# A change to a kernel

A Trainium2 kernel in raw Bass. Each change is traced through the code before it is run; then its result is given, and at the end why.

## The inputs

From the reference program:

~~~python
kernel_name = 'mk_xattn_seq_d2_seqx_r4_96f1b7'
~~~

The reference program's inputs, by name, type and shape:

~~~text
x: float32 [8, 256, 256]
ctx_1024: float32 [8, 256, 256]
L0_xattn_mmha_wq: float32 [256, 256]
L0_xattn_mmha_wq_b: float32 [256]
L0_xattn_mmha_wk: float32 [256, 256]
L0_xattn_mmha_wk_b: float32 [256]
L0_xattn_mmha_wv: float32 [256, 256]
L0_xattn_mmha_wv_b: float32 [256]
L0_xattn_mmha_wo: float32 [256, 256]
L0_xattn_mmha_wo_b: float32 [256]
L0_xattn_mha_wq: float32 [256, 256]
L0_xattn_mha_wq_b: float32 [256]
L0_xattn_mha_wk: float32 [256, 256]
L0_xattn_mha_wk_b: float32 [256]
L0_xattn_mha_wv: float32 [256, 256]
L0_xattn_mha_wv_b: float32 [256]
L0_xattn_mha_wo: float32 [256, 256]
L0_xattn_mha_wo_b: float32 [256]
L0_xattn_ln1_g: float32 [256]
L0_xattn_ln1_b: float32 [256]
L0_xattn_ln2_g: float32 [256]
L0_xattn_ln2_b: float32 [256]
L0_xattn_ln3_g: float32 [256]
L0_xattn_ln3_b: float32 [256]
L0_xattn_ffn_w1: float32 [256, 1024]
L0_xattn_ffn_b1: float32 [1024]
L0_xattn_ffn_w2: float32 [1024, 256]
L0_xattn_ffn_b2: float32 [256]
L1_xattn_sa_wq: float32 [256, 256]
L1_xattn_sa_bq: float32 [256]
L1_xattn_sa_wk: float32 [256, 256]
L1_xattn_sa_bk: float32 [256]
L1_xattn_sa_wv: float32 [256, 256]
L1_xattn_sa_bv: float32 [256]
L1_xattn_sa_wo: float32 [256, 256]
L1_xattn_sa_bo: float32 [256]
L1_xattn_ca_wq: float32 [256, 256]
L1_xattn_ca_bq: float32 [256]
L1_xattn_ca_wk: float32 [256, 256]
L1_xattn_ca_bk: float32 [256]
L1_xattn_ca_wv: float32 [256, 256]
L1_xattn_ca_bv: float32 [256]
L1_xattn_ca_wo: float32 [256, 256]
L1_xattn_ca_bo: float32 [256]
L1_xattn_ln1_g: float32 [256]
L1_xattn_ln1_b: float32 [256]
L1_xattn_ln2_g: float32 [256]
L1_xattn_ln2_b: float32 [256]
L1_xattn_ln3_g: float32 [256]
L1_xattn_ln3_b: float32 [256]
L1_xattn_router_w: float32 [256, 8]
L1_xattn_router_b: float32 [8]
L1_xattn_e_w1: float32 [8, 256, 1024]
L1_xattn_e_b1: float32 [8, 1024]
L1_xattn_e_w2: float32 [8, 1024, 256]
L1_xattn_e_b2: float32 [8, 256]
~~~

## The kernel

This version passes the check below. Parts that the changes do not touch are left out, as marked.

~~~python
from contextlib import ExitStack
import numpy as np
import concourse.bass as bass
from concourse import mybir
F32 = mybir.dt.float32
F32R = mybir.dt.float32r
BF16 = mybir.dt.bfloat16
U32 = mybir.dt.uint32
I32 = mybir.dt.int32
ALU = mybir.AluOpType
ACT = mybir.ActivationFunctionType
AX_X = mybir.AxisListType.X
P = 128
B, S, D = 8, 256, 256
H, DK = 16, 16
FF, E = 1024, 8
TILES = S // P
KC = D // P
FC = FF // P
HPC = H // KC
CALLS = 4
NCALL = CALLS * B
ALL_TILES = B * TILES
EPS = 1e-5
SCALE = DK ** -0.5
MASKED = -1e30
GROUP = 256
GT = GROUP // P
TOP = 2
REGION = 2 * B * S
EXPERT_TILES = REGION // GROUP
SLOT_TILES = (TOP * B * S + E * (GROUP - 1)) // GROUP
assert SLOT_TILES % 2 == 1
PAIRS = SLOT_TILES // 2
PLACES = SLOT_TILES + 2
# ... lines 36 to 38 left out
ROW = D + 3
# ... lines 40 to 49 left out
PRE, POST = (0, 1, FFN), (3, FINAL)
# ... lines 51 to 55 left out
LAG = {"scalar": {"T": 0.1, "q": 1.4, "k": 1.7, "v": 2.0, "out_T": 0.1, "up": 1.4, "head": 0.6, "shift": 0.5, "final_T": 0.5, "out": 1.4, "scale": 2.4},
       "vector": {"max": 0.6, "q": 2.2, "k": 1.9, "shift": 2.8, "wo": 1.6, "down": 0.4, "turn": 0.7, "ln": 0, "apply": 3.6, "router": 0.6, "rank": 1.0},
       "gpsimd": {"mask": 0.6, "bias": 0.2, "ln": 0, "gain": 3.3, "q": 3.7, "k": 2.9, "scatter": 0},
       "sync": {"q": 5.2, "k": 5.8, "shift": 0.5, "store": 0.2, "fetch": 0.3, "context": 0.1}}
AT = {"shares": (68.5, 71.5, 74.0, 77.0), "fill": 79.0, "ln": -7.4, "T": -1.9, "q": 0.4, "k": -0.9, "v": 6.4, "bias": 11.7, "context": 8.3, "max": 14.8, "shift": 28.3, "head": 32.8, "weigh0": 43.7,
# ... lines 61 to 65 left out
def plan_norm(at, lane, stage):
    return [(at, kind, lane, stage) for kind in (("ln", "scale", "gain") if by_three(lane, stage) else ("ln", "apply"))]
def plan_call(n):
    c, lane = divmod(n, B)
    steps = [(AT[kind], kind, lane, c) for kind in ("T", "q", "k", "v", "bias", "shift", "turn", "out_T", "wo")]
# ... lines 71 to 82 left out
    elif c == CALLS - 1:
        steps += plan_norm(AT["final_ln"], lane, FINAL) + [(AT[kind], kind, lane, FINAL) for kind in ("final_T", "store", "router", "rank", "scatter")]
        steps += [(at, "share", lane, i) for i, at in enumerate(AT["shares"])]
# ... lines 86 to 95 left out
def count_steps():
    place, total = {}, {}
    for _, kind, lane, arg in STEPS:
# ... lines 99 to 102 left out
USES = {"T": 1, "q": 1, "k": 1, "v": 1, "shift": 1, "turn": 2, "out_T": 1, "wo": 1, "up": 1, "down": 1, "final_T": 1, "router": 1, "rank": 1}
def count_work():
    uses, n = {}, 0
    for _, kind, lane, arg in STEPS:
# ... lines 107 to 111 left out
def build(nc, t, out):
    with ExitStack() as ctx:
        def sb(name, shape, dt=F32):
            return ctx.enter_context(nc.sbuf_tensor(name, shape, dt))
# ... lines 116 to 120 left out
        w1, w2 = sb("w1", [P, KC, FF]), sb("w2", [P, FC, D])
        b1_expert = sb("b1_expert", [P, E, FC + 1])
        tile_expert = sb("tile_expert", [P, PLACES], I32)
        tile_source = sb("tile_source", [P, PLACES], I32)
        shared = (ident, minus_half, eps, w1, w2, b1_expert, tile_expert, tile_source)
        attention_part(nc, t, x_rows, slots_x, *shared)
        moe_part(nc, t, out, x_rows, slots_x, *shared)
def attention_part(nc, t, x_rows, slots_x, ident, minus_half, eps, w1, w2, b1_expert, tile_expert, tile_source):
    with ExitStack() as ctx:
        def sb(name, shape, dt=F32):
            return ctx.enter_context(nc.sbuf_tensor(name, shape, dt))
# ... lines 132 to 135 left out
        def sem(name):
            return ctx.enter_context(nc.semaphore(name))
        w_qk = ring(2, "w_qk", [P, 2, KC, D])
        w_vo = ring(2, "w_vo", [P, 2, KC, D])
        columns = sb("columns", [P, 3 * CALLS * KC + FC + 2 * len(PRE) * KC])
# ... lines 141 to 146 left out
        bq, bk, bv = ([of_columns(KC) for c in range(CALLS)] for _ in range(3))
        b1 = of_columns(FC)
        pre_gain, pre_shift = ({k: of_columns(KC) for k in PRE} for _ in range(2))
# ... lines 150 to 153 left out
        gain = {k: of_row(CALLS + 1 + i) for i, k in enumerate(POST)}
        shift = {k: of_row(CALLS + 1 + len(POST) + i) for i, k in enumerate(POST)}
# ... lines 156 to 174 left out
        before = sb("before", [P, P], BF16)
        ones = sb("ones", [P, P], BF16)
        logits = sb("logits", [P, TILES, E])
        index = sb("index", [P, TILES, E], U32)
        top = sb("top", [P, TILES, E])
        slot_of = sb("slot_of", [P, TOP, ALL_TILES], U32)
# ... lines 181 to 186 left out
        filler = sb("filler", [P, GT, ROW])
# ... lines 188 to 196 left out
        chosen = sb("chosen", [P, TOP, TILES, E])
        both = sb("both", [P, TILES * E], BF16)
# ... lines 199 to 209 left out
        hidden = sb("hidden", [P, FC, S])
        uses = ("main", FFN, FINAL)
        stats, mean_var, var_eps, rstd, offset = ({k: sb(f"{name}_{k}", [P, TILES] + more) for k in uses} for name, more in (("stats", [6]), ("mean_var", [2]), ("var_eps", []), ("rstd", []), ("offset", [])))
# ... lines 213 to 229 left out
        var_ready = sem("var_ready")
        rstd_ready = sem("rstd_ready")
        h_ready = sem("h_ready")
        scaled = sem("scaled")
        gained = sem("gained")
# ... lines 235 to 256 left out
        hidden_ready = sem("hidden_ready")
# ... lines 258 to 267 left out
        gate = sem("scatter_gate")
# ... lines 269 to 281 left out
        def run(step, lag):
            own = [(when + lag.get(kind, 0), kind, lane, arg) for when, kind, lane, arg in STEPS if kind in step]
            for _, kind, lane, arg in sorted(own, key=lambda one: one[0]):
                step[kind](lane, arg)
        def wait_norm(engine, lane, stage):
            if by_three(lane, stage):
                engine.wait_ge(gained, nth("gain", lane, stage))
# ... lines 289 to 295 left out
        def _(sp):
# ... lines 297 to 309 left out
            def fetch(lane, what):
                if what == "x":
                    load_x(lane)
                elif what == "rows":
                    sp.dma_start(row[:], t["row"].partition_broadcast(P)).then_inc(loaded_row, 16)
# ... lines 315 to 320 left out
                elif what == "router":
                    sp.dma_start(router_w[:], t["router_w"]).then_inc(loaded_router, 16)
                    sp.wait_ge(consts, 2)
                    sp.dma_start(slots_x[E * REGION:E * REGION + GROUP, :].rearrange("(p g) d -> p g d", g=GT), filler[:]).then_inc(filled_rows, 16)
                elif what == "expert":
                    sp.wait_ge(work_full, filled("down", B - 1, TILES - 1))
                    sp.dma_start(w1[:], t["expert_w1"][:, 0:KC, :]).then_inc(expert_loaded, 16)
                    sp.dma_start(w2[:], t["expert_w2"][:, 0:FC, :]).then_inc(expert_loaded, 16)
                    sp.dma_start(b1_expert[:, :, 0:FC], t["expert_b1"]).then_inc(expert_loaded, 16)
                else:
                    _, c = what
# ... lines 332 to 354 left out
            def stack_shift(lane, c):
                buf = (c * B + lane) % 3
                for i in range(SHIFT_PARTS):
                    sp.wait_ge(shift_T_ready[i], nth("shift", lane, c))
                    sp.dma_start(q_stack[buf][PRODUCT_ROWS + i:PRODUCT_ROWS + i + 1], neg_max_T[i][:]).then_inc(shift_stacked[buf], 16)
            def store(lane, _):
                wait_norm(sp, lane, FINAL)
                sp.dma_start(x_rows[0:P * ALL_TILES, :].rearrange("(p m) d -> p m d", p=P)[:, lane * TILES:(lane + 1) * TILES, :], x[lane]).then_inc(stored, 16)
            def fill(lane, _):
# ... lines 364 to 367 left out
                for e in range(E):
                    at = sp.value_load(free_slot[int(later)][0:1, e:e + 1], min_val=0, max_val=E * REGION - 3 * GROUP)
                    if later:
                        sp.dma_start(slots_x[bass.ds(at, GROUP), :].rearrange("(p g) d -> p g d", g=GT), filler[:]).then_inc(filled_rows, 16)
                    else:
                        sp.dma_start(slots_x[bass.ds(at + GROUP, 2 * GROUP), :].rearrange("(r p g) d -> p r g d", r=2, g=GT), filler[:].unsqueeze(1).to_broadcast([P, 2, GT, ROW])).then_inc(filled_rows, 16)
            run({"fetch": fetch, "context": next_context, "q": stack_q, "k": stack_k, "shift": stack_shift, "store": store, "fill": fill}, LAG["sync"])
# ... lines 375 to 379 left out
        def _(pool):
            pool.memset(ident[:], 0.0)
            pool.memset(minus_half[:], -0.5)
            pool.memset(eps[:], EPS)
# ... lines 384 to 386 left out
            pool.sem_inc(consts, 1)
            def inverse_root(lane, stage):
                k = use(stage)
                pool.wait_ge(var_ready, nth("ln", lane, stage))
                if lane > 0 and by_three(lane - 1, stage):
                    pool.wait_ge(scaled, nth("scale", lane - 1, stage))
                pool.tensor_tensor(var_eps[k][:], mean_var[k][:, :, 1], eps[:], ALU.add)
                pool.drain()
                if by_three(lane, stage):
                    pool.tensor_tensor(rstd[k][:], var_eps[k][:], minus_half[:], ALU.pow)
                    pool.drain()
                    pool.tensor_tensor(offset[k][:], mean_var[k][:, :, 0], rstd[k][:], ALU.mult)
                    pool.drain()
                    pool.tensor_tensor(offset[k][:], none[:], offset[k][:], ALU.subtract).then_inc(rstd_ready, 1)
                else:
                    pool.tensor_tensor(rstd[k][:], var_eps[k][:], minus_half[:], ALU.pow).then_inc(rstd_ready, 1)
            def gain_and_shift(lane, stage):
                pool.wait_ge(scaled, nth("scale", lane, stage))
                pool.sem_inc(gate, 1)
                pool.tensor_tensor(x[lane][:], x[lane][:], gain[stage].unsqueeze(1).to_broadcast([P, TILES, D]), ALU.mult)
                pool.drain()
                pool.tensor_tensor(x[lane][:], x[lane][:], shift[stage].unsqueeze(1).to_broadcast([P, TILES, D]), ALU.add).then_inc(gained, 1)
            def other_constants():
# ... lines 410 to 413 left out
                pool.iota(b1_expert[:, :, FC:FC + 1], pattern=[[1, E], [0, 1]], base=0, channel_multiplier=0, allow_small_or_imprecise_dtypes=True)
                for lane in range(B):
                    pool.iota(x_row[lane][:, :, TOKEN:TOKEN + 1].bitcast(U32), pattern=[[1, TILES], [0, 1]], base=lane * TILES, channel_multiplier=ALL_TILES)
# ... lines 417 to 424 left out
                pool.iota(filler[:, :, TOKEN:TOKEN + 1].bitcast(U32), pattern=[[1, GT], [0, 1]], base=P * ALL_TILES, channel_multiplier=GT)
# ... lines 426 to 428 left out
                pool.sem_inc(consts, 1)
            def add_bias(lane, stage):
# ... lines 431 to 433 left out
                pool.tensor_tensor(x[lane], x[lane], bo[stage].unsqueeze(1).to_broadcast([P, TILES, D]), ALU.add).then_inc(x_biased, 1)
            def split_rest(kind, rest, part, rest_ready, ready):
                def step(lane, c):
                    pool.wait_ge(rest_ready, nth(kind, lane, c))
                    pool.sem_inc(gate, 1)
                    pool.tensor_copy(part[1][:], rest[:]).then_inc(ready[1], 1)
                    pool.drain()
                    pool.tensor_tensor(part[2][:], rest[:], part[1][:], ALU.subtract).then_inc(ready[2], 1)
                return step
            def mask(lane, arg):
                c, hd = arg
                pool.wait_ge(probs_ready, exps_done(c * B + lane, hd))
                pool.sem_inc(gate, 1)
                blocks = probs[hd][:].rearrange("p (k s) -> p k s", k=TILES)[:, :, 0:P]
                pool.affine_select(out=blocks, in_=blocks, compare_op=ALU.is_ge, fill=0.0, base=0, pattern=[[0, TILES], [1, P]], channel_multiplier=-1).then_inc(masked, 1)
            def scatter(lane, stage):
# ... lines 450 to 453 left out
                pool.sem_inc(gate, 1)
                for i in range(TILES):
                    for j in range(TOP):
                        pool.indirect_dma_start(slots_x, bass.IndirectOffsetOnAxis(ap=slot_of[:, j, lane * TILES + i:lane * TILES + i + 1], axis=0), x_row[lane][:, i, :], None).then_inc(scattered, 16)
            inverse_root(0, 0)
            pool.wait_ge(h_ready, 1)
            other_constants()
            run({"ln": lambda lane, stage: inverse_root(lane, stage) if (lane, stage) != (0, 0) else None, "gain": gain_and_shift, "bias": add_bias, "q": split_rest("q", q_rest, q_part, q_rest_ready, q_part_ready),
                 "k": split_rest("k", k_rest, k_part, k_rest_ready, k_part_ready), "mask": mask, "scatter": scatter}, LAG["gpsimd"])
        @block.tensor
        def _(pe):
            pe.wait_ge(consts, 1)
            def idle(turns):
                for _ in range(turns):
# ... lines 468 to 538 left out
            def shift_T(lane, c):
                pe.wait_ge(maxima_ready, c * B + lane + 1)
                dst = take("shift", lane, c)
# ... lines 542 to 602 left out
            def rank(lane, stage):
                pe.wait_ge(both_ready, nth("router", lane, stage))
                dst = take("rank", lane, stage)
                for i in range(TILES + 1):
                    here = dst[:, i * E:(i + 1) * E]
                    for j in range(i):
                        last = pe.matmul(here, ones[:], both[:, j * E:(j + 1) * E], start=(j == 0), stop=(j == i - 1 and i == TILES))
                    if i < TILES:
                        last = pe.matmul(here, before[:], both[:, i * E:(i + 1) * E], start=(i == 0), stop=True)
# ... lines 612 to 623 left out
            def down(lane, i):
                pe.wait_ge(hidden_ready, nth("up", lane, FC // 2 - 1))
                dst = take("down", lane, i)
                for f in range(FC):
                    last = pe.matmul(dst[:, 0:D], hidden[:, f, i * P:(i + 1) * P], w2[:, f, :], start=(f == 0), stop=(f == FC - 1))
                last.then_inc(work_full, 1)
            run({"T": rows_T, "q": project_q, "k": project_k, "v": project_v, "max": scores_for_max,
                 "shift": shift_T, "head": scores, "weigh": weigh_values, "turn": turn, "out_T": out_T, "wo": out_project, "up": up, "down": down,
                 "final_T": final_T, "router": router, "rank": rank}, {})
        @block.scalar
        def _(act):
            act.dma_start(columns[:], t["columns"]).then_inc(loaded_columns, 16)
            act.wait_ge(loaded_columns, 16)
            def rows_T(lane, stage):
# ... lines 638 to 646 left out
                act.sem_inc(hT_ready, 1)
            def scale(lane, stage):
# ... lines 649 to 652 left out
                last.then_inc(scaled, 1)
            def final_T(lane, stage):
# ... lines 655 to 657 left out
                act.sem_inc(freed("final_T", lane, stage), 1)
# ... lines 659 to 668 left out
            def ones_rows(i):
                act.activation(k_stack[i][PRODUCT_ROWS:SCORE_ROWS].rearrange("p h s -> p (h s)"), ident[PRODUCT_ROWS:SCORE_ROWS, 0:1].to_broadcast([SHIFT_PARTS, H * S]), ACT.Identity, bias=1.0).then_inc(ones_made, 1)
            def shift_T(lane, c):
                act.wait_ge(work_full, filled("shift", lane, c))
                act.activation(neg_max_T[0][:], bank("shift", lane, c)[0:H, 0:S], ACT.Copy).then_inc(shift_T_ready[0], 1)
            def values(lane, c):
# ... lines 675 to 679 left out
                act.sem_inc(v_ready, 1)
# ... lines 681 to 687 left out
            def out_T(lane, c):
# ... lines 689 to 693 left out
                act.sem_inc(freed("out_T", lane, c), 1)
            def up(lane, j):
                act.wait_ge(work_full, filled("up", lane, j))
                for m in range(2):
                    f = 2 * j + m
                    act.activation(hidden[:, f, :], bank("up", lane, j)[:, m * S:(m + 1) * S], ACT.Relu, bias=b1[:, f:f + 1])
                act.drain()
                act.sem_inc(freed("up", lane, j), 1)
                act.sem_inc(hidden_ready, 1)
# ... lines 703 to 710 left out
            def share(lane, i):
# ... lines 712 to 717 left out
            run({"v": values, "T": rows_T, "q": first_part("q", q_part[0], bq, q_part_ready[0], q_stacked), "k": first_part("k", k_part[0], bk, k_part_ready[0], k_stacked),
                 "shift": shift_T, "head": exps, "out": copy_out, "out_T": out_T, "up": up, "final_T": final_T, "scale": scale, "share": share}, LAG["scalar"])
        @block.vector
        def _(dve):
            def norm(lane, stage):
# ... lines 723 to 729 left out
                for i in range(TILES):
                    dve.bn_stats(stats[k][:, i, :], x[lane][:, i, :])
                dve.drain()
                for i in range(TILES):
                    dve.bn_aggr(mean_var[k][:, i, :], stats[k][:, i, :])
                dve.drain()
                dve.sem_inc(var_ready, 1)
            def apply_norm(lane, stage):
                k = use(stage)
                if stage in POST:
                    for i in range(TILES):
                        dve.scalar_tensor_tensor(out=x[lane][:, i, :], in0=x[lane][:, i, :], scalar=mean_var[k][:, i, 0:1], in1=gain[stage], op0=ALU.subtract, op1=ALU.mult)
                    dve.drain()
                dve.wait_ge(rstd_ready, nth("ln", lane, stage))
                for i in range(TILES):
                    if stage in POST:
                        last = dve.scalar_tensor_tensor(out=x[lane][:, i, :], in0=x[lane][:, i, :], scalar=rstd[k][:, i:i + 1], in1=shift[stage], op0=ALU.mult, op1=ALU.add)
                    else:
                        last = dve.tensor_scalar(h_of.get(stage, h[lane % 2])[:, i, :], x[lane][:, i, :], mean_var[k][:, i, 0:1], rstd[k][:, i:i + 1], ALU.subtract, ALU.mult)
                last.then_inc(h_ready, 1)
                dve.drain()
            def rest(kind, first, dst, bias, first_ready, ready):
                def step(lane, c):
# ... lines 753 to 755 left out
                    for half in range(KC):
                        dve.scalar_tensor_tensor(out=dst[:, half, :], in0=bank(kind, lane, c)[:, half * S:(half + 1) * S], scalar=bias[c][:, half:half + 1],
                                                 in1=first[:, half, :], op0=ALU.add, op1=ALU.subtract)
                    dve.drain()
                    dve.sem_inc(ready, 1)
                    dve.sem_inc(freed(kind, lane, c), 1)
                return step
            def row_max(lane, arg):
# ... lines 764 to 771 left out
                if hd == H - 1:
# ... lines 773 to 777 left out
                    dve.sem_inc(maxima_ready, 1)
            def rest_of_shift(lane, c):
                dve.wait_ge(shift_T_ready[0], nth("shift", lane, c))
                dve.tensor_tensor(neg_max_T[1][:], bank("shift", lane, c)[0:H, 0:S], neg_max_T[0][:], ALU.subtract).then_inc(shift_T_ready[1], 1)
                dve.drain()
                dve.sem_inc(freed("shift", lane, c), 1)
            def normalise(lane, c):
                for qt in range(TILES):
# ... lines 786 to 789 left out
                    dve.tensor_tensor(o[:, qt, :].rearrange("p (h d) -> p h d", d=DK), src[:, :, 0:DK],
                                      inv_sum[:, qt, :].unsqueeze(2).to_broadcast([P, H, DK]), ALU.mult).then_inc(freed("turn", lane, c, qt), 1)
                dve.drain()
                dve.sem_inc(o_ready, 1)
            def attended(lane, c):
                dve.wait_ge(work_full, filled("wo", lane, c))
                dve.wait_ge(x_biased, nth("bias", lane, c))
                dve.tensor_tensor(x[lane], x[lane], bank("wo", lane, c)[:].rearrange("p (t d) -> p t d", t=TILES), ALU.add).then_inc(freed("wo", lane, c), 1)
                dve.drain()
            def fed_forward(lane, i):
                dve.wait_ge(work_full, filled("down", lane, i))
                dve.wait_ge(x_biased, nth("bias", lane, FFN))
                dve.tensor_tensor(x[lane][:, i, :], x[lane][:, i, :], bank("down", lane, i)[:, 0:D], ALU.add).then_inc(x_ready, 1)
                dve.drain()
                dve.sem_inc(freed("down", lane, i), 1)
            def choose(lane, stage):
                dve.wait_ge(work_full, filled("router", lane, stage))
                src = bank("router", lane, stage)[:, 0:TILES * E].rearrange("p (t e) -> p t e", e=E)
                dve.tensor_tensor(logits[:], src, router_b.unsqueeze(1).to_broadcast([P, TILES, E]), ALU.add).then_inc(freed("router", lane, stage), 1)
# ... lines 809 to 817 left out
                dve.tensor_tensor(chosen[:], iota_e[:].unsqueeze(1).unsqueeze(1).to_broadcast(wide), index[:, :, 0:TOP].rearrange("p t k -> p k t").unsqueeze(3).to_broadcast(wide), ALU.is_equal)
                dve.drain()
                dve.tensor_tensor(both[:].rearrange("p (t e) -> p t e", e=E), chosen[:, 0], chosen[:, 1], ALU.add).then_inc(both_ready, 1)
                dve.tensor_tensor(gap[:], ordered, top[:, :, 0:1].to_broadcast([P, TILES, E]), ALU.subtract).then_inc(gaps_ready, 1)
                dve.tensor_copy(x_row[lane][:, :, EXPERT], index[:, :, 0])
            def share(lane, i):
                if i == 1:
                    dve.wait_ge(exps_ready, 2 * lane + 1)
                    dve.tensor_reduce(total[:], gap[:], AX_X, ALU.add)
# ... lines 827 to 829 left out
                    dve.scalar_tensor_tensor(out=ratio[:], in0=gap[:, :, 1], scalar=-1.0, in1=total[:], op0=ALU.add, op1=ALU.mult).then_inc(gaps_ready, 1)
                elif i == 3:
                    dve.wait_ge(exps_ready, 2 * lane + 2)
                    dve.tensor_scalar(shares_sum[:], ratio[:], 1.0, None, ALU.add)
                    dve.drain()
                    dve.reciprocal(x_row[lane][:, :, SHARE], shares_sum[:]).then_inc(shares_ready, 1)
            def then(_):
                dve.drain()
            def tiles_of_experts():
                dve.tensor_copy(tile_expert[:, 0:E], iota_e[:])
                dve.tensor_scalar(tile_source[:, 0:E], iota_e[:], float(EXPERT_TILES), None, ALU.mult)
                then(dve.scalar_tensor_tensor(out=counts[:], in0=iota_e[:], scalar=-float(REGION), in1=next_slot[:], op0=ALU.mult, op1=ALU.add))
                then(dve.tensor_scalar(tiles_i[:], counts[:], float(GROUP - 1), None, ALU.add))
                then(dve.tensor_scalar(tiles_i[:], tiles_i[:], GROUP.bit_length() - 1, None, ALU.logical_shift_right))
                then(dve.tensor_copy(tiles_f[:], tiles_i[:]))
                then(dve.tensor_scalar(tiles_f[:], tiles_f[:], 1.0, None, ALU.max))
                then(dve.tensor_scalar(tiles_f[:], tiles_f[:], 1.0, None, ALU.subtract))
                then(dve.tensor_copy(ends[0][:], tiles_f[:]))
                at = 0
                for step in (1, 2, 4):
                    dve.tensor_copy(ends[1 - at][:, 0:step], ends[at][:, 0:step])
                    then(dve.tensor_tensor(ends[1 - at][:, step:], ends[at][:, step:], ends[at][:, :-step], ALU.add))
                    at = 1 - at
                shape = [P, MORE + 2, E]
                then(dve.tensor_tensor(past[:], ends[at][:].unsqueeze(1).to_broadcast(shape), iota_s[:].unsqueeze(2).to_broadcast(shape), ALU.is_le))
                then(dve.tensor_reduce(passed[:], past[:], AX_X, ALU.add))
                then(dve.tensor_tensor(past[:], past[:], tiles_f[:].unsqueeze(1).to_broadcast(shape), ALU.mult))
                dve.tensor_reduce(start[:], past[:], AX_X, ALU.add)
                dve.tensor_scalar(tile_expert[:, E:], passed[:], float(E - 1), None, ALU.min)
                then(dve.scalar_tensor_tensor(out=source_f[:], in0=passed[:], scalar=float(EXPERT_TILES), in1=iota_s[:], op0=ALU.mult, op1=ALU.add))
                then(dve.scalar_tensor_tensor(out=source_f[:], in0=source_f[:], scalar=1.0, in1=start[:], op0=ALU.add, op1=ALU.subtract))
                then(dve.tensor_scalar(tile_source[:, E:], source_f[:], float(E * EXPERT_TILES), None, ALU.min))
            def give_slots(lane, stage):
                dve.wait_ge(work_full, filled("rank", lane, stage))
                src = bank("rank", lane, stage)[:, 0:(TILES + 1) * E].rearrange("p (t e) -> p t e", e=E)
                dve.tensor_tensor(slot_e[:], src[:, 0:TILES, :], next_slot[:].unsqueeze(1).to_broadcast([P, TILES, E]), ALU.add)
                dve.drain()
                dve.tensor_tensor(next_slot[:], src[:, TILES, :], next_slot[:], ALU.add)
                dve.drain()
                dve.sem_inc(freed("rank", lane, stage), 1)
                dve.tensor_tensor(slot_chosen[:], chosen[:], slot_e[:].unsqueeze(1).to_broadcast([P, TOP, TILES, E]), ALU.mult)
                dve.drain()
                dve.tensor_reduce(slot_f[:], slot_chosen[:], AX_X, ALU.add)
                dve.drain()
                dve.tensor_copy(slot_of[:, :, lane * TILES:(lane + 1) * TILES], slot_f[:]).then_inc(slots_ready, 1)
                if lane == B - 2:
                    dve.wait_ge(filled_rows, 16 + FILLED)
                    dve.tensor_scalar(filler[:, :, TOKEN].bitcast(U32), filler[:, :, TOKEN].bitcast(U32), GROUP, None, ALU.add)
# ... lines 878 to 884 left out
            run({"ln": others(norm), "apply": others(apply_norm), "q": rest("q", q_part[0], q_rest, bq, q_part_ready[0], q_rest_ready), "k": rest("k", k_part[0], k_rest, bk, k_part_ready[0], k_rest_ready),
                 "max": row_max, "shift": rest_of_shift, "turn": normalise, "wo": attended, "down": fed_forward, "router": choose, "rank": give_slots, "share": share}, LAG["vector"])
            tiles_of_experts()
def moe_part(nc, t, out, x_rows, slots_x, ident, minus_half, eps, w1_first, w2_first, b1, tile_expert, tile_source):
    with ExitStack() as ctx:
        def sb(name, shape, dt=F32):
            return ctx.enter_context(nc.sbuf_tensor(name, shape, dt))
        def two(name, shape, dt=F32):
            return [sb(f"{name}{i}", shape, dt) for i in range(2)]
        def sem(name):
            return ctx.enter_context(nc.semaphore(name))
        gain = sb("ln3_gain", [P, D])
        shift = sb("ln3_shift", [P, D])
        w1 = [w1_first, sb("e_w1", [P, KC, FF])]
        w2 = [w2_first, sb("e_w2", [P, FC, D])]
        w1_hi, w1_lo = two("e_w1_hi", [P, KC, FF], F32R), two("e_w1_lo", [P, KC, FF], F32R)
        w2_hi, w2_lo = two("e_w2_hi", [P, FC, D], F32R), two("e_w2_lo", [P, FC, D], F32R)
        b1_e = two("e_b1_", [P, FC + 1])
        b2_e = two("e_b2_", [P, D])
        rows = two("rows", [P, GT, D])
        about = two("about", [P, GT, ROW - D])
        rows_hi, rows_lo = two("rows_hi", [P, KC, GROUP], F32R), two("rows_lo", [P, KC, GROUP], F32R)
        hidden = sb("e_hidden", [P, FC, GROUP])
        hidden_hi, hidden_lo = two("e_hidden_hi", [P, FC, GROUP], F32R), two("e_hidden_lo", [P, FC, GROUP], F32R)
# ... lines 909 to 917 stand in the diff
        bank = [ctx.enter_context(nc.psum_tensor(f"moe{i}", [P, 512], F32)) for i in range(8)]
        up_bank, down_bank, turn_bank = bank[0:4], bank[4:6], bank[6:8]
        x_tiles = slots_x.rearrange("(s g p) d -> p (s g) d", p=P, g=GT)
        x_by_element = x_rows[0:P * ALL_TILES, :].rearrange("(p m) d -> p m d", p=P)
        gate = sem("gate")
        norm_loaded = sem("norm_loaded")
        w1_loaded = [sem(f"w1_loaded{i}") for i in range(2)]
        w2_loaded = [sem(f"w2_loaded{i}") for i in range(2)]
        b2_loaded = [sem(f"b2_loaded{i}") for i in range(2)]
        rows_loaded = [sem(f"rows_loaded{i}") for i in range(2)]
        about_loaded = [sem(f"about_loaded{i}") for i in range(2)]
        w1_hi_ready = sem("w1_hi_ready")
        w1_lo_ready = sem("w1_lo_ready")
        w2_hi_ready = sem("w2_hi_ready")
        w2_lo_ready = sem("w2_lo_ready")
        rows_T_full = sem("rows_T_full")
        rows_hi_ready = sem("rows_hi_ready")
        rows_lo_ready = sem("rows_lo_ready")
        up_full = sem("up_full")
# ... lines 937 to 955 stand in the diff
            def expert(s):
                return sp.value_load(tile_expert[0:1, bass.ds(s, 1)], min_val=0, max_val=E - 1)
            def source(s):
                return sp.value_load(tile_source[0:1, bass.ds(s, 1)], min_val=0, max_val=E * EXPERT_TILES)
            def fetch_first(e, i):
                sp.dma_start(w1[i][:], t["expert_w1"][:, bass.ds(e * KC, KC), :]).then_inc(w1_loaded[i], 16)
            def fetch_second(e, i):
                sp.dma_start(w2[i][:], t["expert_w2"][:, bass.ds(e * FC, FC), :]).then_inc(w2_loaded[i], 16)
            def fetch_bias(e, i):
                sp.dma_start(b2_e[i][:].unsqueeze(1), t["expert_b2"][bass.ds(e, 1), :].partition_broadcast(P)).then_inc(b2_loaded[i], 16)
            def fetch_rows(at, i):
# ... lines 967 to 982 stand in the diff
                sp.wait_ge(w1_lo_ready, (n + 1) * QUARTERS)
                fetch_first(e, i)
                sp.wait_ge(w2_lo_ready, (n + 1) * QUARTERS)
# ... lines 986 to 991 stand in the diff
                    n = j * 2 + 2 - i
                    e, next_e, at = expert(n + 2), expert(n + 1), source(n + 2)
                    step(n, i, e, at)
                    sp.wait_ge(result_ready, n)
                    fetch_bias(next_e, 1 - i)
            for i in range(2):
                sp.wait_ge(w1_loaded[i], 16 * (PAIRS + 1))
                sp.wait_ge(w2_loaded[i], 16 * (PAIRS + 1))
# ... lines 1000 to 1006 stand in the diff
                sp.dma_start(z[b][:], x_by_element[:, b * TILES:(b + 1) * TILES, :]).then_inc(z_loaded[b], 16)
# ... lines 1008 to 1016 stand in the diff
                pool.wait_ge(w2_loaded[i], 16 * nth)
# ... lines 1018 to 1023 stand in the diff
                pool.tensor_tensor(result[i][:], result[i][:], share[i][:].unsqueeze(2).to_broadcast([P, GT, D]), ALU.mult)
                pool.drain()
                pool.wait_ge(added[1 - i], ADDED * nth)
                pool.sem_inc(gate, 1)
                for m in range(GT):
                    pool.indirect_dma_start(x_rows, bass.IndirectOffsetOnAxis(ap=token[i][:, m:m + 1], axis=0), result[i][:, m, :], None, compute_op=ALU.add).then_inc(added[i], 16)
            for q in range(QUARTERS):
                pool.tensor_copy(w2_hi[0][:, 2 * q:2 * q + 2, :], w2[0][:, 2 * q:2 * q + 2, :]).then_inc(w2_hi_ready, 1)
            for i in range(2):
                pool.memset(result[i][:], 0.0)
                pool.iota(token[i][:], pattern=[[1, GT]], base=P * ALL_TILES + i * GROUP, channel_multiplier=GT)
            pool.drain()
            pool.sem_inc(gate, 1)
# ... lines 1037 to 1061 stand in the diff
                pe.wait_ge(rows_loaded[i], 16 * nth)
                for k in range(KC):
                    for m in range(GT):
                        last = pe.transpose(turn_bank[i][:, k * GROUP + m * P:k * GROUP + (m + 1) * P], rows[i][:, m, k * P:(k + 1) * P], ident[:])
                last.then_inc(rows_T_full, 1)
            def pair_products(dst, lhs, rhs, first, end):
                for m, (a, b) in enumerate(((0, 0), (1, 0), (0, 1))):
                    last = pe.matmul(dst, lhs[a], rhs[b], start=first and m == 0, stop=end and m == 2)
                return last
            def up(n, i, quarters=range(QUARTERS)):
                if quarters[0] == 0:
                    pe.wait_ge(rows_lo_ready, n + 1)
                for q in quarters:
                    pe.wait_ge(w1_lo_ready, n * QUARTERS + q + 1)
                    if not isinstance(n, int):
                        pe.wait_ge(hidden_ready, (n - 1) * QUARTERS + q + 1)
# ... lines 1078 to 1083 left out
            def down(n, i):
                for m in range(GT):
                    for f in range(FC):
                        if m == 0 and f % 2 == 0:
                            pe.wait_ge(w2_lo_ready, n * QUARTERS + f // 2 + 1)
                            pe.wait_ge(hidden_lo_ready, n * QUARTERS + f // 2 + 1)
                        last = pair_products(down_bank[i][:, m * D:(m + 1) * D], [h[i][:, f, m * P:(m + 1) * P] for h in (hidden_hi, hidden_lo)],
                                             [w[i][:, f, :] for w in (w2_hi, w2_lo)], f == 0, f == FC - 1)
# ... lines 1092 to 1095 left out
            up(0, 0, range(2, QUARTERS))
            with pe.Fori(0, PAIRS) as j:
# ... lines 1098 to 1104 left out
        def _(act):
            def first_high(i, nth, q):
                if q == 0 and nth is not None:
                    act.wait_ge(w1_loaded[i], 16 * nth)
                cols = slice(q * 2 * P, (q + 1) * 2 * P)
                act.activation(w1_hi[i][:, :, cols], w1[i][:, :, cols], ACT.Copy).then_inc(w1_hi_ready, 1)
            def rows_high(n, i):
                act.wait_ge(rows_T_full, n + 1)
# ... lines 1113 to 1119 stand in the diff
                        act.wait_ge(hidden_lo_ready, (n - 1) * QUARTERS + q + 1)
                    act.wait_ge(up_full, n * QUARTERS + q + 1)
                    for m in range(2):
                        f = 2 * q + m
                        last = act.activation(hidden[:, f, :], up_bank[q][:, m * GROUP:(m + 1) * GROUP], ACT.Gelu, bias=b1_e[i][:, f:f + 1])
                    last.then_inc(hidden_ready, 1)
                    act.drain()
                    act.activation(hidden_hi[i][:, 2 * q:2 * q + 2, :], hidden[:, 2 * q:2 * q + 2, :], ACT.Copy).then_inc(hidden_hi_ready, 1)
            for q in range(QUARTERS):
# ... lines 1129 to 1132 left out
            step(0, 0, 1, range(2, QUARTERS))
            with act.Fori(0, PAIRS) as j:
                for i in (1, 0):
                    n = j * 2 + 2 - i
                    step(n, i, j + 2 - i)
                    rows_high(n + 1, 1 - i)
            for b in range(B):
                act.wait_ge(offset_ready, b // 2 + 1)
                for m in range(TILES):
                    at = b * TILES + m
                    last = act.activation(z[b][:, m, :], z[b][:, m, :], ACT.Identity, scale=rstd[:, at:at + 1], bias=offset[:, at:at + 1])
# ... lines 1144 to 1154 stand in the diff
                dve.tensor_tensor(w1_lo[i][:, :, cols], w1[i][:, :, cols], w1_hi[i][:, :, cols].bitcast(F32), ALU.subtract).then_inc(w1_lo_ready, 1)
            def second_low(s, i, q):
                dve.wait_ge(w2_hi_ready, s * QUARTERS + q + 1)
                dve.tensor_tensor(w2_lo[i][:, 2 * q:2 * q + 2, :], w2[i][:, 2 * q:2 * q + 2, :], w2_hi[i][:, 2 * q:2 * q + 2, :].bitcast(F32), ALU.subtract).then_inc(w2_lo_ready, 1)
            def rows_low(n, i):
                dve.wait_ge(rows_hi_ready, n + 1)
                dve.tensor_tensor(rows_lo[i][:].rearrange("p k g -> p (k g)"), turn_bank[i][:], rows_hi[i][:].bitcast(F32).rearrange("p k g -> p (k g)"), ALU.subtract).then_inc(rows_lo_ready, 1)
# ... lines 1162 to 1184 stand in the diff
                hidden_low(0, 0, q)
                if q == 1:
# ... lines 1187 to 1232 stand in the diff
             ("L1_xattn_sa_w{}", "L1_xattn_sa_b{}"), ("L1_xattn_ca_w{}", "L1_xattn_ca_b{}")]
PRE_NORMS = ["L0_xattn_ln1", "L0_xattn_ln2", "L0_xattn_ln3"]
POST_NORMS = ["L1_xattn_ln1", "L1_xattn_ln2"]
def packed(a):
    def by_rows(w):
        return w.reshape(-1, P, w.shape[-1]).transpose(1, 0, 2)
    def by_heads(w):
        return by_rows(w).reshape(P, KC, HPC, KC, DK).transpose(0, 1, 3, 4, 2).reshape(P, KC, D)
# ... lines 1241 to 1247 left out
    out["w_qk"] = np.stack([np.stack([by_heads(a[w.format("q")]), by_heads(a[w.format("k")])], axis=1) for w, _ in ATTENTION])
    out["w_vo"] = np.stack([np.stack([by_rows(a[w.format("v")]), by_rows(a[w.format("o")])], axis=1) for w, _ in ATTENTION])
    out["ffn_w1"], out["ffn_w2"] = by_rows(a["L0_xattn_ffn_w1"]), by_rows(a["L0_xattn_ffn_w2"])
    out["router_w"] = by_rows(a["L1_xattn_router_w"])
    out["columns"] = np.concatenate([column_by_heads(a[b.format("q")]) for _, b in ATTENTION] + [column_by_heads(a[b.format("k")]) for _, b in ATTENTION]
                                    + [column(a[b.format("v")]) for _, b in ATTENTION] + [column(a["L0_xattn_ffn_b1"])]
                                    + [column(a[n + "_g"]) for n in PRE_NORMS] + [column(a[n + "_b"]) for n in PRE_NORMS], axis=1)
    out["row"] = np.concatenate([a[b.format("o")] for _, b in ATTENTION] + [a["L0_xattn_ffn_b2"]] + [a[n + "_g"] for n in POST_NORMS] + [a[n + "_b"] for n in POST_NORMS]
                                + [a["L1_xattn_router_b"]])
    out["expert_w1"] = a["L1_xattn_e_w1"].reshape(E * KC, P, FF).transpose(1, 0, 2)
    out["expert_w2"] = a["L1_xattn_e_w2"].reshape(E * FC, P, D).transpose(1, 0, 2)
    out["expert_b1"] = a["L1_xattn_e_b1"].reshape(E, FC, P).transpose(2, 0, 1)
    out["expert_b2"] = a["L1_xattn_e_b2"]
    out["end_gain"], out["end_shift"] = a["L1_xattn_ln3_g"], a["L1_xattn_ln3_b"]
# ... lines 1262 to 1275 left out
~~~

## The check

Each version is built for the chip and then run in the instruction-level simulator with its race detector on. The run must end, and the outputs must be finite and agree with the reference within bounds. A version can fail by a data race, a semaphore race, a deadlock, NaN or inf, wrong values, a read of memory that it has not written, or a refusal by the build. The simulator fills memory that was never written with NaN and refuses most reads of bytes that still belong to an earlier tile. The race detector takes semaphore waits and drains, with what follows from them, as order. Queue order serves between TensorE's matmuls and transposes, except in the row-tile case below; on another engine it does not order a compute instruction's write after an earlier compute instruction's read, whatever the distance. It also counts as data races, when nothing orders them, two engines on one PSUM bank and 32-partition quadrant, reads included; two matmuls from different row tiles of one tiling mode into one bank and quadrant; and two Pool instructions in which different Q7 cores both read or both write the same 16 partitions, the cores being counted from each operand's start partition. A wait on an engine's compute instruction covers its earlier compute instructions. Most reads of SBUF or PSUM bytes last written under another tensor's name are refused, padding included.

## Change 1, to the kernel above

~~~diff
--- before.py
+++ after.py
@@ -909,9 +909,8 @@
         result = two("result", [P, GT, D])
         token = two("token", [P, GT], U32)
         chosen = two("e_chosen", [P, GT])
-        share = two("share", [P, GT])
+        share, less = two("share", [P, GT]), two("e_less", [P, GT])
         z = [sb(f"z{b}", [P, TILES, D]) for b in range(B)]
-        y = [sb(f"e_y{i}", [P, TILES, D]) for i in range(4)]
         stats = [sb(f"e_stats{b}", [P, TILES, 6]) for b in range(B)]
         mean_var = sb("e_mean_var", [P, ALL_TILES, 2])
         var_eps, rstd, offset = (sb(name, [P, ALL_TILES]) for name in ("e_var_eps", "e_rstd", "e_offset"))
@@ -937,19 +936,20 @@
         hidden_ready = sem("e_hidden_ready")
         hidden_hi_ready = sem("hidden_hi_ready")
         hidden_lo_ready = sem("hidden_lo_ready")
-        b1_ready = sem("e_b1_ready")
+        b1_loaded = [sem(f"b1_loaded{i}") for i in range(2)]
         down_full = sem("down_full")
         row_data_ready = sem("row_data_ready")
         result_ready = sem("result_ready")
         added = [sem(f"added{i}") for i in range(2)]
         z_loaded = [sem(f"z_loaded{b}") for b in range(B)]
         var_ready, rstd_ready, offset_ready = sem("e_var_ready"), sem("e_rstd_ready"), sem("e_offset_ready")
-        normal_ready, scaled = sem("normal_ready"), sem("scaled")
+        normal_ready, gained = sem("normal_ready"), sem("e_gained")
         y_ready = sem("y_ready")
-        y_out = [sem(f"y_out{i}") for i in range(4)]
+        y_out = sem("y_out")
         QUARTERS = FC // 2
         ADDED = 16 * GT
         last_tile = SLOT_TILES - 1
+        GAIN_BY_DVE = (3, 6)
         block = ctx.enter_context(nc.Block())
         @block.sync
         def _(sp):
@@ -967,16 +967,18 @@
                 sp.dma_start(rows[i][:], x_tiles[:, bass.ds(at * GT, GT), 0:D]).then_inc(rows_loaded[i], 16)
             def fetch_about(at, i):
                 sp.dma_start(about[i][:], x_tiles[:, bass.ds(at * GT, GT), D:ROW]).then_inc(about_loaded[i], 16)
+            def fetch_first_bias(e, i):
+                sp.dma_start(b1_e[i][:].unsqueeze(1), b1[:, bass.ds(e, 1), :]).then_inc(b1_loaded[i], 16)
             fetch_rows(0, 0)
             fetch_first(1, 1)
+            fetch_first_bias(0, 0)
             fetch_rows(EXPERT_TILES, 1)
+            fetch_first_bias(1, 1)
             fetch_about(0, 0)
             fetch_about(EXPERT_TILES, 1)
+            fetch_second(1, 1)
             fetch_bias(0, 0)
-            fetch_second(1, 1)
             fetch_bias(1, 1)
-            sp.dma_start(gain[:], t["end_gain"].partition_broadcast(P)).then_inc(norm_loaded, 16)
-            sp.dma_start(shift[:], t["end_shift"].partition_broadcast(P)).then_inc(norm_loaded, 16)
             def step(n, i, e, at):
                 sp.wait_ge(rows_T_full, n + 1)
                 fetch_rows(at, i)
@@ -986,6 +988,8 @@
                 fetch_second(e, i)
                 sp.wait_ge(row_data_ready, n + 1)
                 fetch_about(at, i)
+                sp.wait_ge(hidden_ready, (n + 1) * QUARTERS)
+                fetch_first_bias(e, i)
             step(0, 0, 2, 2 * EXPERT_TILES)
             with sp.Fori(0, PAIRS) as j:
                 for i in (1, 0):
@@ -1000,7 +1004,9 @@
                 sp.wait_ge(b2_loaded[i], 16 * (PAIRS + 1))
                 sp.wait_ge(rows_loaded[i], 16 * (PAIRS + 2 - i))
                 sp.wait_ge(about_loaded[i], 16 * (PAIRS + 2 - i))
-            sp.wait_ge(norm_loaded, 16 * 2)
+                sp.wait_ge(b1_loaded[i], 16 * (PAIRS + 2 - i))
+            sp.dma_start(gain[:], t["end_gain"].partition_broadcast(P)).then_inc(norm_loaded, 16)
+            sp.dma_start(shift[:], t["end_shift"].partition_broadcast(P)).then_inc(norm_loaded, 16)
             for i in range(2):
                 sp.wait_ge(added[i], ADDED * (PAIRS + 2 - i))
             for b in range(B):
@@ -1008,9 +1014,9 @@
             out_rows = out.rearrange("b (t p) d -> p (b t) d", p=P)
             for b in range(B):
                 sp.wait_ge(y_ready, b + 1)
-                sp.dma_start(out_rows[:, b * TILES:(b + 1) * TILES, :], y[b % 4][:]).then_inc(y_out[b % 4], 16)
-            for i in range(4):
-                sp.wait_ge(y_out[i], 16 * (B // 4))
+                sp.dma_start(out_rows[:, b * TILES:(b + 1) * TILES, :], z[b][:]).then_inc(y_out, 16)
+            sp.wait_ge(norm_loaded, 16 * 2)
+            sp.wait_ge(y_out, 16 * B)
         @block.gpsimd
         def _(pool):
             def second_high(i, nth):
@@ -1018,6 +1024,18 @@
                 pool.sem_inc(gate, 1)
                 for q in range(QUARTERS):
                     pool.tensor_copy(w2_hi[i][:, 2 * q:2 * q + 2, :], w2[i][:, 2 * q:2 * q + 2, :]).then_inc(w2_hi_ready, 1)
+            def row_data(i, nth):
+                pool.wait_ge(about_loaded[i], 16 * nth)
+                pool.wait_ge(b1_loaded[i], 16 * nth)
+                pool.wait_ge(added[i], ADDED * nth)
+                pool.sem_inc(gate, 1)
+                pool.tensor_copy(token[i][:], about[i][:, :, 0].bitcast(U32))
+                pool.tensor_scalar(chosen[i][:], about[i][:, :, 1], b1_e[i][:, FC:FC + 1], 1.0, ALU.is_equal, ALU.subtract)
+                pool.tensor_scalar(less[i][:], about[i][:, :, 2], 2.0, 1.0, ALU.mult, ALU.subtract)
+                pool.drain()
+                pool.tensor_tensor(chosen[i][:], chosen[i][:], less[i][:], ALU.mult)
+                pool.drain()
+                pool.tensor_tensor(share[i][:], chosen[i][:], about[i][:, :, 2], ALU.add).then_inc(row_data_ready, 1)
             def add_rows(n, i, nth):
                 pool.wait_ge(result_ready, n + 1)
                 pool.sem_inc(gate, 1)
@@ -1037,25 +1055,33 @@
             for i in range(2):
                 for m in range(GT):
                     pool.indirect_dma_start(x_rows, bass.IndirectOffsetOnAxis(ap=token[i][:, m:m + 1], axis=0), result[i][:, m, :], None).then_inc(added[i], 16)
+            row_data(0, 1)
             with pool.Fori(0, PAIRS) as j:
                 for i in (1, 0):
                     n = j * 2 + 2 - i
                     pool.wait_ge(up_full, n * QUARTERS + 1)
                     second_high(i, j + 1)
+                    row_data(i, j + 2 - i)
                     add_rows(n - 1, 1 - i, j + 2 - i)
             add_rows(last_tile, 0, PAIRS + 1)
-            def gain_of(b):
-                pool.wait_ge(normal_ready, b + 1)
-                pool.tensor_tensor(z[b][:], z[b][:], gain[:].unsqueeze(1).to_broadcast([P, TILES, D]), ALU.mult).then_inc(scaled, 1)
-            for pair in range(B // 2):
+            def inverse_root(pair):
                 both = slice(pair * 2 * TILES, (pair + 1) * 2 * TILES)
                 pool.wait_ge(var_ready, pair + 1)
                 pool.tensor_tensor(rstd[:, both], var_eps[:, both], minus_half[:, 0:1].to_broadcast([P, 2 * TILES]), ALU.pow).then_inc(rstd_ready, 1)
-                for b in (2 * pair - 2, 2 * pair - 1):
-                    if b >= 0:
-                        gain_of(b)
-            for b in (B - 2, B - 1):
-                gain_of(b)
+            def gain_of(b):
+                pool.wait_ge(normal_ready, b + 1)
+                pool.tensor_tensor(z[b][:], z[b][:], gain[:].unsqueeze(1).to_broadcast([P, TILES, D]), ALU.mult).then_inc(gained, 1)
+            pool.wait_ge(norm_loaded, 16 * 2)
+            inverse_root(0)
+            inverse_root(1)
+            gain_of(0)
+            inverse_root(2)
+            gain_of(1)
+            gain_of(2)
+            inverse_root(3)
+            for b in range(3, B):
+                if b not in GAIN_BY_DVE:
+                    gain_of(b)
         @block.tensor
         def _(pe):
             def turn(n, i, nth):
@@ -1113,7 +1139,7 @@
                 act.activation(rows_hi[i][:].rearrange("p k g -> p (k g)"), turn_bank[i][:], ACT.Copy).then_inc(rows_hi_ready, 1)
             def step(n, i, nth, quarters=range(QUARTERS)):
                 if quarters[0] == 0:
-                    act.wait_ge(b1_ready, n + 1)
+                    act.wait_ge(b1_loaded[i], 16 * nth)
                 for q in quarters:
                     first_high(1 - i, nth, q)
                     if not isinstance(n, int):
@@ -1144,11 +1170,6 @@
                 last.then_inc(normal_ready, 1)
         @block.vector
         def _(dve):
-            def then(_):
-                dve.drain()
-            def fetch_bias(s, i):
-                e = dve.value_load(tile_expert[0:1, bass.ds(s, 1)], min_val=0, max_val=E - 1)
-                dve.tensor_copy(b1_e[i][:].unsqueeze(1), b1[:, bass.ds(e, 1), :]).then_inc(b1_ready, 1)
             def first_low(s, i, q):
                 dve.wait_ge(w1_hi_ready, s * QUARTERS + q + 1)
                 cols = slice(q * 2 * P, (q + 1) * 2 * P)
@@ -1162,23 +1183,12 @@
             def hidden_low(n, i, q):
                 dve.wait_ge(hidden_hi_ready, n * QUARTERS + q + 1)
                 dve.tensor_tensor(hidden_lo[i][:, 2 * q:2 * q + 2, :], hidden[:, 2 * q:2 * q + 2, :], hidden_hi[i][:, 2 * q:2 * q + 2, :].bitcast(F32), ALU.subtract).then_inc(hidden_lo_ready, 1)
-            def row_data(i, nth, loads):
-                dve.wait_ge(about_loaded[i], 16 * loads)
-                dve.wait_ge(added[i], ADDED * nth)
-                dve.tensor_copy(token[i][:], about[i][:, :, 0].bitcast(U32))
-                dve.tensor_scalar(chosen[i][:], about[i][:, :, 1], b1_e[i][:, FC:FC + 1], 1.0, ALU.is_equal, ALU.subtract)
-                dve.drain()
-                dve.tensor_tensor(chosen[i][:], chosen[i][:], about[i][:, :, 2], ALU.add)
-                dve.drain()
-                dve.scalar_tensor_tensor(out=share[i][:], in0=chosen[i][:], scalar=-1.0, in1=chosen[i][:], op0=ALU.mult, op1=ALU.max).then_inc(row_data_ready, 1)
             def add_bias(n, i, nth):
                 dve.wait_ge(b2_loaded[i], 16 * nth)
                 dve.wait_ge(down_full, n + 1)
                 dve.tensor_tensor(result[i][:], down_bank[i][:].rearrange("p (g d) -> p g d", g=GT), b2_e[i][:].unsqueeze(1).to_broadcast([P, GT, D]), ALU.add).then_inc(result_ready, 1)
             for q in range(QUARTERS):
                 first_low(0, 0, q)
-            fetch_bias(0, 0)
-            fetch_bias(1, 1)
             rows_low(0, 0)
             for q in range(QUARTERS):
                 first_low(1, 1, q)
@@ -1187,46 +1197,52 @@
                     rows_low(1, 1)
             for q in range(QUARTERS):
                 second_low(0, 0, q)
-            row_data(0, 1, 1)
             with dve.Fori(0, PAIRS) as j:
                 for i in (1, 0):
                     n = j * 2 + 2 - i
-                    fetch_bias(n + 1, 1 - i)
                     for q in range(QUARTERS):
                         first_low(n + 1, 1 - i, q)
                         hidden_low(n, i, q)
                     rows_low(n + 1, 1 - i)
                     for q in range(QUARTERS):
                         second_low(n, i, q)
-                    row_data(i, j + 2 - i, j + 2 - i)
                     add_bias(n - 1, 1 - i, j + 1)
             add_bias(last_tile, 0, PAIRS + 1)
-            dve.wait_ge(norm_loaded, 16 * 2)
+            def moments(b):
+                dve.wait_ge(z_loaded[b], 16)
+                for m in range(TILES):
+                    dve.bn_stats(stats[b][:, m, :], z[b][:, m, :])
+                dve.drain()
+                for m in range(TILES):
+                    dve.bn_aggr(mean_var[:, b * TILES + m, :], stats[b][:, m, :])
+            def variances(pair):
+                both = slice(pair * 2 * TILES, (pair + 1) * 2 * TILES)
+                moments(2 * pair)
+                moments(2 * pair + 1)
+                dve.drain()
+                dve.tensor_scalar(var_eps[:, both], mean_var[:, both, 1], EPS, None, ALU.add).then_inc(var_ready, 1)
             def offset_of(pair):
                 both = slice(pair * 2 * TILES, (pair + 1) * 2 * TILES)
                 dve.wait_ge(rstd_ready, pair + 1)
                 dve.scalar_tensor_tensor(out=offset[:, both], in0=mean_var[:, both, 0], scalar=-1.0, in1=rstd[:, both], op0=ALU.mult, op1=ALU.mult).then_inc(offset_ready, 1)
+            def gain_of(b):
+                dve.wait_ge(normal_ready, b + 1)
+                dve.tensor_tensor(z[b][:], z[b][:], gain[:].unsqueeze(1).to_broadcast([P, TILES, D]), ALU.mult)
+                dve.drain()
             def shift_of(b):
-                dve.wait_ge(scaled, b + 1)
-                if b >= 4:
-                    dve.wait_ge(y_out[b % 4], 16 * (b // 4))
-                dve.tensor_tensor(y[b % 4][:], z[b][:], shift[:].unsqueeze(1).to_broadcast([P, TILES, D]), ALU.add).then_inc(y_ready, 1)
+                if b in GAIN_BY_DVE:
+                    gain_of(b)
+                else:
+                    dve.wait_ge(gained, b + 1 - sum(other < b for other in GAIN_BY_DVE))
+                dve.tensor_tensor(z[b][:], z[b][:], shift[:].unsqueeze(1).to_broadcast([P, TILES, D]), ALU.add).then_inc(y_ready, 1)
+            dve.wait_ge(norm_loaded, 16 * 2)
             for pair in range(B // 2):
-                for b in (2 * pair, 2 * pair + 1):
-                    dve.wait_ge(z_loaded[b], 16)
-                    for m in range(TILES):
-                        dve.bn_stats(stats[b][:, m, :], z[b][:, m, :])
-                    dve.drain()
-                    for m in range(TILES):
-                        dve.bn_aggr(mean_var[:, b * TILES + m, :], stats[b][:, m, :])
-                dve.drain()
-                both = slice(pair * 2 * TILES, (pair + 1) * 2 * TILES)
-                dve.tensor_scalar(var_eps[:, both], mean_var[:, both, 1], EPS, None, ALU.add).then_inc(var_ready, 1)
-                if pair >= 1:
-                    for b in (2 * pair - 2, 2 * pair - 1):
-                        shift_of(b)
-                offset_of(pair)
-            for b in (B - 2, B - 1):
+                variances(pair)
+                if pair > 0:
+                    offset_of(pair - 1)
+            shift_of(0)
+            offset_of(B // 2 - 1)
+            for b in range(1, B):
                 shift_of(b)
 _OUT = ((B, S, D), "float32")
 ATTENTION = [("L0_xattn_mmha_w{}", "L0_xattn_mmha_w{}_b"), ("L0_xattn_mha_w{}", "L0_xattn_mha_w{}_b"),
~~~

### Trace

1. Hunks in order.
- Tensors: adds `less` (two [P, GT]) and drops the four `y` tiles.
- Semaphores: `b1_ready` becomes `b1_loaded[2]`, `scaled` becomes `gained`, `y_out` becomes one semaphore, and `GAIN_BY_DVE = (3, 6)` is new.
- SP prologue: `fetch_first_bias` copies SBUF `b1` into `b1_e[i]`, `fetch_second(1, 1)` moves, and the gain and shift loads leave.
- SP step: a `hidden_ready` wait and a bias refetch are added.
- SP tail: drains `b1_loaded`, loads gain and shift, and stores from `z[b]`.
- Pool: gains `row_data`, called once before the loop and once per tile in it. The tail becomes `inverse_root` and `gain_of`.
- ScalarE: waits on `b1_loaded[i]`.
- VectorE: loses `fetch_bias` and `row_data` (with its `about_loaded` and `added` waits). The tail is reordered and `shift_of` works in place.

2. Bias counts. Each `b1_loaded[i]` gets one prologue load. `step(0, 0, ...)` adds a second on buffer 0, and each trip adds one per buffer. Tile 1 needs nth = 1 (prologue) and tile 2 needs nth = 2 (step of tile 0). The final wait is `16 * (PAIRS + 2 - i)`: buffer 0 has 1 + 1 + PAIRS and buffer 1 has 1 + PAIRS. All counts match.

3. May the refetch overwrite `b1_e[i]` while it is read? Its readers are the Gelu activations of tile n and Pool's `tensor_scalar` with `b1_e[i][:, FC:FC + 1]`. SP waits `row_data_ready >= n + 1` and `hidden_ready >= (n + 1) * QUARTERS` first. Both readers had waited for the earlier load, so loads on one semaphore do not overlap either. Closed by those two waits.

4. Arithmetic of the new `row_data`. `chosen` is 0 on a match, else -1; `less` is 2s - 1. The product is 0 or 1 - 2s, and adding s gives s or 1 - s. The old form, max of ±(chosen + s), gives s or |s - 1|. These agree for shares in [0, 1]. All operands are in SBUF, which Pool may access. The drains separate the dependent instructions.

5. `share[i]` and `token[i]` on Pool. `share[0]` of tile 0 is followed by the drains of `row_data(1, ...)` before `add_rows(0, ...)` reads it. Later tiles have the drain after the multiply in the intervening `add_rows`. The overwrite two tiles later follows that same drain, and `token[i]` is overwritten only after `added[i] >= ADDED * nth`, so the scatter that reads it has landed.

6. The wait removed from VectorE. The old VectorE `row_data` held `dve.wait_ge(added[i], ADDED * nth)`, which also stood before `add_bias` wrote `result[i]`. Scatter DMAs of the tile two earlier read that `result[i]` and increment `added[i]`. Now `add_bias` has only:
`dve.wait_ge(b2_loaded[i], 16 * nth)` and `dve.wait_ge(down_full, n + 1)`.
Does another chain carry the order?

7. A middle trip, N. VectorE runs `second_low(N, i, q)` and then `add_bias(N - 1, 1 - i, ...)`. `second_low` waits `w2_hi_ready >= N * QUARTERS + q + 1`, produced by Pool's `second_high` in trip N. Pool's trip N - 1 held `row_data(1 - i, ...)`, whose wait on `added[1 - i]` covers the scatter of tile N - 3. That is exactly the one reading the buffer `add_bias(N - 1)` overwrites. With N = 3: `add_bias(2, 0, ...)` follows `second_high` of tile 3, which follows Pool's `row_data(0, 2)` of tile 2, which waited for the scatter of tile 0. The steady state holds.

8. The last tile, after the loop. Let L = `last_tile` = 2 * PAIRS. `add_bias(last_tile, 0, PAIRS + 1)` writes `result[0]`, read by the scatter of tile L - 2. Pool issues that scatter in trip L - 1 through `add_rows`, after `row_data(1, ...)`. In trip L Pool runs `second_high(0, ...)`, then `row_data(0, PAIRS + 1)` with the wait `added[0] >= ADDED * (PAIRS + 1)`. There is no trip L + 1, so no later `second_high` tells VectorE that this wait passed. The `w2_hi_ready` values of tile L come before it and show only that the scatter was issued. The Trainium skill's DMA page says that landing is known from the full completion increment, so issue is not enough.

9. Do the two remaining waits help? The last `b2_loaded[0]` increment comes from SP's trip L - 1, after `step(L - 1, ...)` (`row_data_ready >= L`, tile L - 1) and `result_ready >= L - 1`. Pool's `row_data` of tile L - 1 waited on `added[1]` and preceded the scatter of L - 2, so it says nothing of it. `down_full >= L + 1` rests on TensorE, whose printed waits are `w2_lo_ready` and `hidden_lo_ready`; neither reaches `row_data_ready` of tile L or `added[0]`. Some TensorE lines are left out, including the loop body. `add_rows(L - 1, ...)` also waits on `added[0]`, but that is on Pool and its result goes only to `added[1]`. Nothing that gates `down(L)` waits for the `rows`, `w1` and `about` fetches of SP's trip L. So the VectorE write of `result[0]` and the DMA read of `result[0]` stand unordered. In the old code VectorE's `row_data` in trip L carried exactly this wait.

10. Deadlock. Pool in trip n needs `about`, `b1` and `w2` of tile n, fetched in SP's step n - 2. That step waits only for tile n - 2's hidden, row data and low parts, all of earlier trips. No cycle appears.

11. Tail counts. Pool does gains 0, 1, 2, 4, 5, 7. VectorE for b = 4 waits `gained >= 4`, for b = 7 `gained >= 6`; both match. Pool's `gain_of(2)` needs `normal_ready >= 3`, hence `offset_of(1)`, which VectorE runs after `variances(2)`; `rstd` 2 is already done on Pool. `inverse_root(3)` then precedes VectorE's `offset_of(3)`, and VectorE's `shift_of(0)` needs only gain 0.

12. In-place `z[b]`: VectorE's gain is followed by a drain and the store waits `y_ready >= b + 1`. The one `y_out` semaphore is awaited only at its total, 16 * B. The gain and shift loads finish under `norm_loaded >= 32` on both engines.

13. Weighing. Everything new closes except the epilogue `add_bias`, which lost its only order against the scatter of tile L - 2. Even if timing leaves that DMA finished early, a detector that works from waits should report it. The residual doubt is an unseen TensorE wait. The forecast is a data race on `result[0]` after the loop.

Verdict before the run: it fails with a data race (chance of passing: 10 in 100).

### Result

The version failed with a data race.

~~~text
RaceCondition: Single-core race (core 0)
WRITE(result0) without proper synchronization with prior op READ(result0) that updates added0 to 368, but this WRITE only waited on added0 >= 352. The prior op is SDMA packets on SWDGE queue 0 (qPoolDynamic) engines 0,1,2,3,4,5,6,7,8,9,10,11,12,13,14,15 (#76 on engine 0).
Prior Instruction I-15221 :  PL DMACopy out=[dt.float32@x_rows_set:[[256, 2560], [1, 256]]] in=[dt.float32@result0_set:[[512, 128], [1, 256]], dt.uint32@token0_set:[[2, 128], [1, 1]], R[Pool_last_index_15219]] queue=qPoolDynamic mode=Copy oob_is_err=True cce_op=AluOpType.add single_packet=False ant_dge_precooked=False  update:S[added0]+=16
Current Instruction I-16036 : DVE TensorTensor wait:S[down_full]>=23 out=[dt.float32@result0_set:[[512, 128], [1, 512]]] in=[dt.float32@moe4_set:[[512, 128], [1, 512]], dt.float32@e_b2_0_set:[[256, 128], [0, 2], [1, 256]]] op=AluOpType.add  update:S[result_ready]++1
~~~

## Trying a fix

Steps 8 and 9 found this fault: last_tile is 22, hence down_full >= 23, and the message names the first scatter of tile 20, which takes added0 to 368. Only 352 was awaited; add_bias must itself wait for ADDED * (PAIRS + 1) = 384 before writing result[0].

~~~diff
--- before.py
+++ after.py
@@ -1186,4 +1186,5 @@
             def add_bias(n, i, nth):
                 dve.wait_ge(b2_loaded[i], 16 * nth)
+                dve.wait_ge(added[i], ADDED * nth)
                 dve.wait_ge(down_full, n + 1)
                 dve.tensor_tensor(result[i][:], down_bank[i][:].rearrange("p (g d) -> p g d", g=GT), b2_e[i][:].unsqueeze(1).to_broadcast([P, GT, D]), ALU.add).then_inc(result_ready, 1)
~~~

Each added[i] gets one ADDED from the prologue scatter and one per tile, so add_bias of tiles 2k and 2k + 1 needs ADDED * (k + 1), which its nth gives in the loop and after it. The next increment waits for result_ready from this add_bias, so neither a semaphore race nor a cycle appears: the awaited scatter needs only earlier results. The tail counts also match. What remains is a fault hidden behind this one or in left-out lines. Chance of passing: 90 in 100.

The patched version passed the check.

The pass bears out the cause: with the wait in `add_bias` the race is gone, and no second fault showed. That is the simulator's check; the patched version was not run on a chip. The patch cures the fault. In the loop the wait repeats order that step 7 traced; only the call after the loop lacked it. Pool keeps `row_data`; of what the change took off VectorE, only this wait comes back.

## Why change 1 failed

The rule comes from the DMA page of the Trainium skill: only its full semaphore increment tells that a DMA's data has landed. An engine that rewrites the source buffer must therefore come after a wait or an explicit drain that covers it, its own or another engine's whose order is passed on.

Before the change VectorE's own `row_data(0, 12, 12)`, in the last trip of its loop, held the wait on `added[0]` for `ADDED` * 12 and stood ahead of `add_bias(last_tile, 0, PAIRS + 1)`.

On a chip the write could change rows that the scatter is still reading; whether timing would expose it is not run.

The trace in hindsight. Step 8 decided it: "There is no trip L + 1", so no later `second_high` carries the landing to VectorE. Step 7 correctly showed why earlier tiles hold.

Step 10 is false in "waits only for tile n - 2's hidden, row data and low parts": `step` also has `sp.wait_ge(rows_T_full, n + 1)`, and the SP loop waits on `result_ready`. Step 5 is false in "that same drain": the first drain between the read of `share[i]` and its overwrite belongs to that tile's own `add_rows`, not the intervening one. Neither slip touches the verdict.

Step 9 is false in "whose printed waits are `w2_lo_ready` and `hidden_lo_ready`": those are the waits of `down`, and the printed TensorE code also waits on `rows_loaded`, `rows_lo_ready`, `w1_lo_ready` and `hidden_ready`. Step 9 also rested on left-out TensorE lines. The result settles that doubt: the message gives VectorE's knowledge as only `added0` >= 352. The trace named no second fault, and the patched version showed none.

To carry over. When a block that holds a DMA-completion wait moves to another engine, check each buffer the old engine still rewrites, and trace the replacement order through the last call after the loop, where no later trip passes it on.
